# A change to a kernel

A Trainium2 kernel in raw Bass. Each change is traced through the code before it is run; then its result is given, and at the end why.

## The inputs

From the reference program:

~~~python
kernel_name = 'mk_gnn_preln_d4_gnn_r32_772ee2'
~~~

The reference program's inputs, by name, type and shape:

~~~text
x: float32 [3125, 96]
src: int32 [53125]
dst: int32 [53125]
edge_attr_4: float32 [53125, 4]
L0_gnn_W_in: float32 [96, 96]
L0_gnn_b_in: float32 [96]
L0_gnn_gcn_W: float32 [3, 96, 96]
L0_gnn_gcn_b: float32 [3, 96]
L0_gnn_W_out: float32 [96, 96]
L0_gnn_b_out: float32 [96]
L1_gnn_W_node: float32 [96, 96]
L1_gnn_b_node: float32 [96]
L1_gnn_g_node: float32 [96]
L1_gnn_beta_node: float32 [96]
L1_gnn_W_edge: float32 [4, 96]
L1_gnn_b_edge: float32 [96]
L1_gnn_g_edge: float32 [96]
L1_gnn_beta_edge: float32 [96]
L1_gnn_W_msg: float32 [288, 96]
L1_gnn_b_msg: float32 [96]
L1_gnn_g_msg: float32 [96]
L1_gnn_beta_msg: float32 [96]
L2_gnn_W: float32 [96, 96]
L2_gnn_att_src: float32 [96]
L2_gnn_att_dst: float32 [96]
L2_gnn_bias: float32 [96]
L3_gnn_Wl: float32 [96, 96]
L3_gnn_bl: float32 [96]
L3_gnn_Wr: float32 [96, 96]
L3_gnn_gamma: float32 [96]
L3_gnn_beta: float32 [96]
~~~

## The kernel

This version passes the check below. Parts that the changes do not touch are left out, as marked.

~~~python
import concourse.bass as bass
import numpy as np
from concourse import mybir
from contextlib import ExitStack
DT = mybir.dt
ALU = mybir.AluOpType
ACT = mybir.ActivationFunctionType
AX = mybir.AxisListType
N, E, D, DE = 3125, 53125, 96, 4
P = 125
B = N // P
T = E // P
W = 10
NWIN = -(-N // W)
NPAD = NWIN * W
U = 8
S = -(-(T + NWIN - 1) // U) * U
RING = 4
AHEAD = 3
SPAD = S + AHEAD
RC, RR = 5, T // 5
ROUND = 12582912.0
G = 5
NG = B // G
PB = [(b * 500, min(500, N - b * 500)) for b in range(7)]
DST = PB[-1:] + PB[:-1]
# ... lines 27 to 33 stand in the diff
def build_program(nc, x, dst_tiles, src_tiles, dst_lanes, dst_runs, src_runs, edge_attr_T, weights_T,
                  weights_msg_edge, edge_W, edge_cols, bias_rows, out):
    fp32, fp16, bf16, i32, i16, u32 = DT.float32, DT.float16, DT.bfloat16, DT.int32, DT.int16, DT.uint32
    ctx = ExitStack()
    with ctx:
        def sb(name, shape, dt):
            return ctx.enter_context(nc.sbuf_tensor(name, shape, dt))
        def sem(name):
            return ctx.enter_context(nc.semaphore(name))
        def carver(region):
            at = [0]
            def take(lanes, words):
                piece = region[0:lanes, at[0]:at[0] + words]
                at[0] += words
                assert at[0] <= region.shape[1], at[0]
                return piece
# ... lines 50 to 56 left out
        CT = sb("counts_T", [P, B, NPAD], fp16)
        CT_words = CT[:, :, :].rearrange("p b n -> p (b n)").bitcast(fp32)
        NWORDS = B * NPAD // 2
        CT_own = [CT[:, :, :].rearrange("p b n -> p (b n)")[:, 0:(B - 1) * (NPAD + P)].rearrange("p (b w) -> p b w", b=B - 1)[:, :, 0:P],
                  CT[:, B - 1:B, (B - 1) * P:B * P]]
        SETUP = 12600
        POOL_ZEROS, DVE_ZEROS = 5600, 4400
        X = sb("X", [P, B, D], fp32)
        AR = sb("arena", [128, 9125], fp32)
        ident = sb("ident", [P, P], fp32)
        identb = sb("identb", [P, P], bf16)
        ones = sb("ones", [P, P], fp32)
        iota_w = sb("iota_w", [P, B * W], i16)
        WT = sb("weights", [D + 1, 8, D], fp32)
        ROWS = sb("node_row_params", [P, 4, D], fp32)
# ... lines 72 to 74 left out
        lnm = sb("lnm", [P, B], fp32)
# ... lines 76 to 82 left out
        take = carver(CT_words[:, NWORDS - SETUP:NWORDS])
# ... lines 84 to 94 left out
        take = carver(AR)
# ... lines 96 to 110 left out
        take = carver(below_words)
# ... lines 112 to 114 left out
        iota_n = X[:, :, :].rearrange("p b c -> p (b c)").bitcast(i16)[:, 0:3126]
        take = carver(AR)
        ea = take(DE + 1, 2 * G * P).rearrange("p (s w) -> p s w", s=2)
        RE = take(D, 2 * G * P).rearrange("p (s w) -> p s w", s=2)
        squares = take(P, G * P)
        SO, Dr = (take(P, 2 * G * D).rearrange("p (s k c) -> p s k c", s=2, k=G) for _ in range(2))
# ... lines 121 to 128 left out
        src_idx = take(P, 4 * G).bitcast(i32).rearrange("p (s k) -> p s k", s=4)
        turn = take(1, 1)
        msq = same[:, 0:D]
        dst_sb = QB[:, :, :, :].rearrange("p s k c -> p (s k c)")[:, 0:T].bitcast(i32)
        tail_hot = [AR[0:P, w:w + P] for w in [*range(2400, 2400 + 4 * P, P), *range(3605, 3605 + 11 * P, P),
                                               *range(5150, 5150 + 10 * P, P)]]
# ... lines 135 to 149 stand in the diff
        dst_first = sb("dst_first", [P, 1], i32)
        H = AR[0:P, 0:2400].rearrange("p (b c) -> p b c", c=D)
        SPL = AR[0:P, 2400:4800].bitcast(fp16).rearrange("p (s b c) -> p s b c", s=2, c=D)
        take = carver(AR[:, 4800:6000])
        top_spread = take(P, P)
        maxima = take(P, len(PB))
        top, half_scale, unscale = take(P, 1), take(P, 1), take(P, 1)
        dinv_unscaled = take(P, B)
        Y = AR[0:P, 2400:4800].rearrange("p (b c) -> p b c", c=D)
        TB = AR[0:D + 1, 6000:9125]
        TMP = [AR[0:P, 6000 + n0:6000 + n0 + nn // P * D].rearrange("p (b c) -> p b c", c=D) for n0, nn in PB]
        PS = ctx.enter_context(nc.psum_tensor("PS", [128, 4096], fp32))
        PT = [PS[:, 1024 * k:1024 * k + 640].rearrange("p (k c) -> p k c", c=128) for k in range(2)]
        PO = [PS[:, 2048 + 1024 * k:2048 + 1024 * k + 640].rearrange("p (k c) -> p k c", c=128) for k in range(2)]
        psR = [PS[0:P, 1024 * k:1024 * k + 640].rearrange("p (k c) -> p k c", c=128)[:, :, 0:D] for k in (1, 2)]
# ... lines 165 to 180 stand in the diff
        attr_ones, ld_attr, sq_read, sq_total = sem("attr_ones"), sem("ld_attr"), sem("sq_read"), sem("sq_total")
        ea_ones, stat_pre, feat_free, stat_sums = sem("ea_ones"), sem("stat_pre"), sem("feat_free"), sem("stat_sums")
        edge_shift, edge_const, edge_const_psum, ld_e = sem("edge_shift"), sem("edge_const"), sem("edge_const_psum"), sem("ld_e")
        ld_ea = [sem(f"ld_ea{k}") for k in range(2)]
        ld_idx = [sem(f"ld_idx{k}") for k in range(4)]
        ld_d = [sem(f"ld_d{k}") for k in range(2)]
        st_s = [sem(f"st_s{k}") for k in range(2)]
        rows_here = [sem(f"rows_here{k}") for k in range(4)]
        pq_ready, p_stored, q_stored, q_first, d_scattered = (
            sem("pq_ready"), sem("p_stored"), sem("q_stored"), sem("q_first"), sem("d_scattered"))
        pre_psum, pre_relu, src_in, z_ready, q_step, s_step, y_done, sq_done, sq_summed, rpart_psum = (
            sem("pre_psum"), sem("pre_relu"), sem("src_in"), sem("z_ready"), sem("q_step"), sem("s_step"), sem("y_done"),
            sem("sq_done"), sem("sq_summed"), sem("rpart_psum"))
        last_idx, last_here, tails_hot, lanes_iota = sem("last_idx"), sem("last_here"), sem("tails_hot"), sem("lanes_iota")
        ld_dst, ld_last, node_part_done, layer_done = sem("ld_dst"), sem("ld_last"), sem("node_part_done"), sem("layer_done")
        def reach(eng, s, v):
            if not isinstance(v, int) or v > 0:
                eng.wait_ge(s, v)
        def chunks(eng, body):
            for c in range(5):
                body(0, c)
            with eng.Fori(0, (NCH - 9) // 4) as it:
                for c in range(5, 9):
                    body(it, c)
            for c in range(5, 9):
                body((NCH - 9) // 4, c)
        def ring(it, c, n):
# ... lines 208 to 222 stand in the diff
        step_rows, step_cols, tile_tables, step_tables, step_tables_used = (
            sem("step_rows"), sem("step_cols"), sem("tile_tables"), sem("step_tables"), sem("step_tables_used"))
        runs_below, runs_below_sum, run_rows_known, runs_counted = (
            sem("runs_below"), sem("runs_below_sum"), sem("run_rows_known"), sem("runs_counted"))
        run_rows_here = [sem(f"run_rows_here{k}") for k in range(2)]
        left_dist, left_hot = sem("left_dist"), sem("left_hot")
        onehots, step_counts, counts_added = sem("onehots"), sem("step_counts"), sem("counts_added")
        h_ready, hT_psum, hT_sbuf = sem("h_ready"), sem("hT_psum"), sem("hT_sbuf")
        prod_psum, prod_used = sem("prod_psum"), sem("prod_used")
        top_ready = sem("top_ready")
        split_ready, agg_psum, agg_sbuf = sem("split_ready"), sem("agg_psum"), sem("agg_sbuf")
        var_ready, std_ready = sem("var_ready"), sem("std_ready")
        y_ready, bn_sum = sem("y_ready"), sem("bn_sum")
        tb_ones = sem("tb_ones")
        out_ready, stored = sem("out_ready"), sem("stored")
        block = ctx.enter_context(nc.Block())
        @block.sync
        def _(sp):
# ... lines 241 to 244 left out
            with nc.allow_non_contiguous_dma(reason="the last dst of each run"):
# ... lines 246 to 250 left out
            sp.dma_start(X[:, :, :], x.rearrange("(b p) c -> p b c", p=P)).then_inc(ld_x, 16)
            for k, row in enumerate((11, 12, 13, 4)):
                sp.dma_start(ROWS[:, k, :], bias_rows[row:row + 1, :].to_broadcast([P, D])).then_inc(ld_p, 16)
# ... lines 254 to 257 left out
            def load_attr(i):
                sp.dma_start(attr[0:DE, :], edge_attr_T[:, bass.ds(i * (G * P), G * P)]).then_inc(ld_attr, 16)
                sp.dma_start(F_runs[:, bass.ds(i * G, G), :], zeros.rearrange("p (k c) -> p k c", k=G)).then_inc(d_zero, 16)
# ... lines 261 to 268 left out
            for k in range(4):
                sp.dma_start(ROWS[:, k, :], bias_rows[14 + k:15 + k, :].to_broadcast([P, D])).then_inc(ld_p, 16)
# ... lines 271 to 275 left out
            def load_idx(it, c):
                slot, used = ring(it, c, 4)
                reach(sp, rows_here[slot], used * (16 * G))
                sp.dma_start(src_idx[:, slot, :], src_runs[:, bass.ds((it * 4 + c) * G, G)]).then_inc(ld_idx[slot], 16)
# ... lines 280 to 286 left out
            def load_attr_and_dst(it, c):
                slot, i = c % 2, it * 4 + c
                reach(sp, pre_psum, i - 1)
                sp.dma_start(ea[0:DE, slot, :], edge_attr_T[:, bass.ds(i * (G * P), G * P)]).then_inc(ld_ea[slot], 16)
# ... lines 291 to 295 left out
                sp.dma_start(Dr[:, slot, :, :], F_runs[:, bass.ds(i * G, G), :]).then_inc(ld_d[slot], 16)
            def store(it, c):
                i = it * 4 + c
                sp.wait_ge(s_step, i * G + G)
                sp.dma_start(S_runs[:, bass.ds(i * G, G), :], SO[:, c % 2, :, :]).then_inc(st_s[c % 2], 16)
# ... lines 301 to 312 left out
            for k, row in enumerate((18, 19, 20, 9)):
                sp.dma_start(ROWS[:, k, :], bias_rows[row:row + 1, :].to_broadcast([P, D])).then_inc(ld_p, 16)
            sp.wait_ge(layer_done, 3)
            for k in range(2):
                sp.dma_start(ROWS[:, k, :], bias_rows[21 + k:22 + k, :].to_broadcast([P, D])).then_inc(ld_p, 16)
# ... lines 318 to 323 left out
        def _(pool):
# ... lines 325 to 329 left out
            pool.memset(ident[:, :], 0.0).then_inc(pool_consts, 1)
            pool.memset(ones[:, :], 1.0).then_inc(pool_consts, 1)
# ... lines 332 to 336 left out
            pool.tensor_copy(identb[:, :], ident[:, :]).then_inc(pool_consts, 1)
# ... lines 338 to 341 left out
            for q in range(2):
                for b in range(B):
# ... lines 344 to 346 left out
                    pool.indirect_dma_start(out=run_ring[:, n % 2, :], out_offset=None, in_=dst_runs,
                                            in_offset=bass.IndirectOffsetOnAxis(ap=row_of[:, q, b:b + 1].bitcast(u32), axis=0)
# ... lines 349 to 351 left out
            for b in range(B):
                pool.indirect_dma_start(out=F_dram, out_offset=bass.IndirectOffsetOnAxis(ap=row_of[:, 0, b:b + 1].bitcast(u32), axis=0),
# ... lines 354 to 357 left out
            pool.indirect_dma_start(out=QB[:, 0, 0, :], out_offset=None, in_=Q_dram,
                                    in_offset=bass.IndirectOffsetOnAxis(ap=dst_first[:, :].bitcast(u32), axis=0)).then_inc(q_first, 16)
            pool.wait_ge(p_stored, 16)
            pool.wait_ge(pq_ready, 3)
            def gathers(it, c):
                (slot, used), i = ring(it, c, 4), it * 4 + c
                pool.wait_ge(ld_idx[slot], used * 16 + 16)
                reach(pool, s_step, (i - 3) * G)
                reach(pool, sq_done, i - 3)
                reach(pool, turns, i)
                pool.tensor_tensor(turn, node_id[0:1, 0:1], node_id[0:1, 0:1], ALU.add).then_inc(turns, 1)
                for k in range(G):
                    pool.indirect_dma_start(out=Z[:, slot, k, :], out_offset=None, in_=P_dram,
                                            in_offset=bass.IndirectOffsetOnAxis(ap=src_idx[:, slot, k:k + 1].bitcast(u32), axis=0)
                                            ).then_inc(rows_here[slot], 16)
            chunks(pool, gathers)
            pool.wait_ge(sq_summed, NCH)
            pool.iota(iota_f, pattern=[[1, P]], base=0, channel_multiplier=0,
                      allow_small_or_imprecise_dtypes=True).then_inc(lanes_iota, 1)
            for k in range(2):
                pool.wait_ge(st_s[k], 16 * (NCH // 2 + (k == 0)))
            pool.wait_ge(last_idx, 1)
            for b in range(B):
# ... lines 381 to 391 stand in the diff
            def link(ins):
                chain[0] += 1
                ins.then_inc(dve_chain, 1)
                dve.wait_ge(dve_chain, chain[0])
            def floor_div(out, in_, d):
                link(dve.tensor_scalar(out, in_, 1.0 / d, 0.5 / d - 0.5, ALU.mult, ALU.add))
                link(dve.tensor_scalar(out, out, ROUND, ROUND, ALU.add, ALU.subtract))
# ... lines 399 to 402 left out
            link(dve.tensor_tensor(r_d, r_w1, r_w0, ALU.subtract))
# ... lines 404 to 406 left out
            link(dve.tensor_tensor(r_o, r_cum, r_d, ALU.subtract))
# ... lines 408 to 410 left out
            dve.tensor_tensor(r_v, r_w0, r_o, ALU.subtract).then_inc(step_rows, 1)
# ... lines 412 to 434 left out
            HALF = S // 2
# ... lines 436 to 454 left out
            dve.engine_nop().then_inc(feat_free, 1)
            dve.wait_ge(counts_zero, 4)
            def onehot(slot, n):
                dve.tensor_scalar(onehotR[:, slot, :], iota_w[:, :], keyR[:, bass.ds(n, 1)], None, ALU.is_equal).then_inc(onehots, 1)
            for n in range(AHEAD):
                onehot(n, n)
            dve.engine_nop().then_inc(counts_added, RING)
            def count_adds(first, steps):
                _, win = nc.values_load_multi_w_load_instructions(
# ... lines 464 to 487 left out
            def over_blocks(v, nb=B):
                return v.unsqueeze(2).to_broadcast([P, nb, D])
            def over_nodes(v, nb=B):
                return v.to_broadcast([P, nb, D])
# ... lines 492 to 519 left out
            def blocks_of(k):
                n0, nn = PB[k]
# ... lines 522 to 526 left out
            def find_scale():
                link(dve.tensor_reduce(top, maxima, AX.X, ALU.max))
                dve.tensor_scalar(top_spread, ones[:, :], top, None, ALU.mult).then_inc(top_ready, 1)
                dve.wait_ge(prod_psum, n_prod[0] + 1)
                dve.tensor_reduce(top, PO[n_prod[0] % 2][0:P, 0, 0:P], AX.X, ALU.max).then_inc(prod_used, 1)
# ... lines 532 to 568 left out
            dve.tensor_tensor(tcol[:, D:D + 1], s_(1), s_(5), ALU.subtract).then_inc(edge_const, 1)
# ... lines 570 to 583 left out
            for l in range(3):
# ... lines 585 to 588 left out
                def conv(k, bl, nb, ps):
                    dve.tensor_tensor(TMP[k], ps, over_blocks(dinv_unscaled[:, bl], nb), ALU.mult).then_inc(prod_used, 1)
# ... lines 591 to 600 left out
            def to_x(bl, ps, g):
                dve.tensor_tensor(X[:, bl, :], ps, X[:, bl, :], ALU.add).then_inc(prod_used, 1)
# ... lines 603 to 605 left out
            dve.engine_nop().then_inc(layer_done, 1)
# ... lines 607 to 610 left out
            def sum_nodes(v, row):
                dve.tensor_reduce(row, v.rearrange("p b c -> p c b"), AX.X, ALU.add).then_inc(y_ready, 1)
                n_bn[0] += 1
                dve.wait_ge(bn_sum, n_bn[0])
            def batch_norm(v, square, gamma, beta, use, then=None):
# ... lines 616 to 621 left out
                dve.tensor_scalar(scale, PS[0:P, 0:D].unsqueeze(1), 1.0 / N, BN_EPS, ALU.mult, ALU.add).then_inc(var_ready, 1)
# ... lines 623 to 642 left out
            dve.tensor_copy(row_of[:, 1, :], lnm[:, :]).then_inc(last_idx, 1)
# ... lines 644 to 651 left out
            dve.engine_nop().then_inc(pq_ready, 1)
            products(copy_to(Y))
            dve.engine_nop().then_inc(pq_ready, 1)
            dve.wait_ge(p_stored, 16)
            products(relu_to_y)
            dve.engine_nop().then_inc(pq_ready, 1)
# ... lines 658 to 663 left out
            dve.engine_nop().then_inc(node_part_done, 1)
            def step_q(it, c, k):
                slot, i = c % 2, it * 4 + c
# ... lines 667 to 693 left out
            def edge_step(it, c):
                (slot, used), i, z = ring(it, c, 4), it * 4 + c, Z[:, c % 4, :, :]
                dve.wait_ge(rpart_psum, i + 1)
                dve.wait_ge(rows_here[slot], used * (16 * G) + 16 * G)
# ... lines 698 to 715 left out
            dve.tensor_reduce(scale, msg_sq.rearrange("p (k c) -> p c k", k=G), AX.X, ALU.add).then_inc(sq_read, 1)
# ... lines 717 to 728 left out
            link(dve.tensor_tensor(H, H, over_blocks(valid[:, :]), ALU.mult))
# ... lines 730 to 732 left out
            link(dve.tensor_copy(mean, PS[0:P, 0:D]))
            link(dve.tensor_scalar(bn_rows[:, :, :], bn_rows[:, :, :], 1.0 / E, None, ALU.mult))
            link(dve.tensor_tensor(msq, mean, mean, ALU.mult))
            link(dve.tensor_tensor(scale, scale, msq, ALU.subtract))
            dve.tensor_scalar(scale, scale, 0.0, BN_EPS, ALU.max, ALU.add).then_inc(var_ready, 1)
            rsqrt(scale)
            link(dve.tensor_tensor(scale, scale, ROWS[:, 2, :], ALU.mult))
            link(dve.tensor_tensor(msq, mean, scale, ALU.mult))
            link(dve.tensor_tensor(mean, ROWS[:, 3, :], msq, ALU.subtract))
            link(dve.tensor_tensor(H, H, over_nodes(bn_rows[:, 1:2, :]), ALU.mult))
            link(dve.tensor_tensor(X[:, :, :], X[:, :, :], H, ALU.add))
            link(dve.tensor_tensor(H, over_blocks(deg[:, :]), over_nodes(bn_rows[:, 0:1, :]), ALU.mult))
            link(dve.tensor_tensor(X[:, :, :], X[:, :, :], H, ALU.add))
            dve.engine_nop().then_inc(layer_done, 1)
# ... lines 747 to 749 left out
            for k in range(2):
                link(dve.tensor_tensor(W3[:, :], WT[0:D, 0, :], ROWS[0:D, k, :], ALU.mult))
                link(dve.tensor_reduce(ecols[:, k:k + 1], W3[:, :], AX.X, ALU.add))
            dve.engine_nop().then_inc(att_w, 1)
            def to_hs(bl, ps, g):
                logit_parts = PO[n_prod[0] % 2][0:P, :, D:D + 2]
                for k, col in enumerate((a_src, a_dst)):
                    dve.tensor_copy(col[:, bl], logit_parts[:, :, k:k + 1].rearrange("p b o -> p (b o)"))
                dve.tensor_copy(HS[:, bl, 0:D], ps).then_inc(prod_used, 1)
            products(to_hs)
            link(dve.memset(HS[:, :, D:D + 1], 1.0))
# ... lines 761 to 846 stand in the diff
            dve.engine_nop().then_inc(layer_done, 1)
            layer_norm(signal=False)
            split(LN_SCALE, False)
            dve.engine_nop().then_inc(h_ready, 1)
            link(dve.tensor_scalar(lnm[:, :], deg[:, :], 1.0, LN_SCALE, ALU.max, ALU.mult))
            link(dve.reciprocal(lnm[:, :], lnm[:, :]))
            def own_part(bl, ps, g):
                dve.tensor_tensor(H[:, bl, :], ps, over_nodes(ROWS[:, 3:4, :], G), ALU.add).then_inc(prod_used, 1)
            products(own_part)
            def mean_part(k, bl, nb, ps):
                dve.tensor_tensor(TMP[k], ps, over_blocks(lnm[:, bl], nb), ALU.mult).then_inc(prod_used, 1)
# ... lines 858 to 861 left out
            batch_norm(H, Y, ROWS[:, 0:1, :], ROWS[:, 1:2, :],
                       use=lambda bl: dve.scalar_tensor_tensor(X[:, bl, :], H[:, bl, :], 0.0, X[:, bl, :], ALU.max, ALU.add
                                                               ).then_inc(out_ready, 1))
        @block.tensor
        def _(pe):
            pe.wait_ge(step_rows, 1)
            pe.wait_ge(pool_consts, 9)
            for k, r in enumerate((5, 6, 7)):
                for c in range(RC):
                    last = pe.matmul(PS[0:RR, k * RC + c:k * RC + c + 1], rows[:, r, c * RR:(c + 1) * RR], ones[0:1, 0:1],
                                     start=True, stop=True)
            last.then_inc(step_cols, 1)
            pe.wait_ge(tile_tables, 1)
            HALF = S // 2
            for h in range(2):
                for q in range(4):
                    for c in range(RC):
                        last = pe.matmul(PS[0:P, (4 * h + q) * 512:(4 * h + q) * 512 + HALF], tq[:, q, c, :],
                                         sel[:, c, h * HALF:(h + 1) * HALF], start=(c == 0), stop=(c == RC - 1))
            last.then_inc(step_tables, 1)
            pe.wait_ge(runs_below, 1)
            pe.wait_ge(step_tables_used, 1)
            for q in range(2):
                for b in range(B):
                    last = pe.matmul(PS[0:P, q * B + b:q * B + b + 1], below[:, q, b * P:(b + 1) * P], ones_b, start=True, stop=True)
            last.then_inc(runs_below_sum, 1)
# ... lines 888 to 897 left out
            with pe.Fori(0, stats) as it:
                for j in range(U):
# ... lines 900 to 903 left out
                    if j < G:
                        last = pe.matmul(psF[:, j, :], eW[:, :], attr[:, j * P:(j + 1) * P], start=True, stop=True)
                    if j == G - 1:
                        last.then_inc(stat_pre, 1)
# ... lines 908 to 912 left out
            def transposes(grouped=False):
                pe.wait_ge(prod_used, n_prod[0]) if n_prod[0] else None
                for g in range(NG):
# ... lines 916 to 920 left out
                    for k in range(G):
                        last = pe.transpose(PT[n_t[0] % 2][0:D, k, 0:P], H[:, g * G + k, :], ident[:, :])
                    last.then_inc(hT_psum, 1)
                    n_t[0] += 1
                pe.wait_ge(hT_sbuf, n_t[0])
            def products(w, rows_in, more=None):
                for g in range(NG):
                    if n_prod[0] >= 2:
                        pe.wait_ge(prod_used, n_prod[0] - 1)
                    for k in range(G):
                        n0 = (g * G + k) * P
                        last = pe.matmul(PO[n_prod[0] % 2][0:P, k, 0:D], TB[0:rows_in, n0:n0 + P], WT[0:rows_in, w, :],
                                         start=True, stop=True)
                        if more is not None:
                            last = pe.matmul(PO[n_prod[0] % 2][0:P, k, D:D + 2], TB[0:D, n0:n0 + P], more, start=True, stop=True)
                    last.then_inc(prod_psum, 1)
                    n_prod[0] += 1
            def edge_sums(w):
                done = len(PB) * n_agg[0]
                n_agg[0] += 1
                def src_block(k, b, first=False, final=False):
                    n0, nn = PB[k]
                    for s in range(2):
                        last = pe.matmul(PS[0:D, 512 * (k % 4):512 * (k % 4) + nn],
# ... lines 945 to 948 left out
                def product(k):
                    n0, nn = PB[k]
                    pe.wait_ge(agg_sbuf, done + k + 1)
                    reach(pe, prod_used, n_prod[0] - 1)
                    for c in range(nn // P):
                        last = pe.matmul(PO[n_prod[0] % 2][0:P, c, 0:D], TB[0:D, n0 + c * P:n0 + (c + 1) * P], WT[0:D, w, :],
                                         start=True, stop=True)
                    last.then_inc(prod_psum, 1)
# ... lines 957 to 977 left out
            pe.matmul(PS[0:D + 1, 0:D], tcol, W3[:, :], start=True, stop=True).then_inc(edge_const_psum, 1)
# ... lines 979 to 981 left out
            for l in range(3):
                pe.wait_ge(top_ready, l + 1)
                reach(pe, prod_used, n_prod[0] - 1)
                pe.matmul(PO[n_prod[0] % 2][0:P, 0, 0:P], top_spread, ident[:, :], start=True, stop=True).then_inc(prod_psum, 1)
# ... lines 986 to 995 left out
            def sums_over_lanes(*rows):
                for r in rows:
                    n_bn[0] += 1
                    pe.wait_ge(y_ready, n_bn[0])
                    pe.matmul(PS[0:P, 0:D], ones[:, :], bn_rows[:, r, :], start=True, stop=True).then_inc(bn_sum, 1)
            sums_over_lanes(0, 1)
            pe.wait_ge(prod_used, n_prod[0])
            def pre(it, c):
                (slot, used), i = ring(it, c, 2), it * 4 + c
                pe.wait_ge(ld_ea[slot], used * 16 + 16)
                reach(pe, pre_relu, i)
                for k in range(G):
                    last = pe.matmul(psE[:, k, :], eW[:, :], ea[:, slot, k * P:(k + 1) * P], start=True, stop=True)
                last.then_inc(pre_psum, 1)
            def edge_step(it, c):
                i = it * 4 + c
                pe.wait_ge(pre_relu, i + 1)
                reach(pe, src_in, i - 1)
                for k in range(G):
                    last = pe.matmul(psR[c % 2][:, k, :], RE[:, c % 2, k * P:(k + 1) * P], W3[:, :], start=True, stop=True)
                last.then_inc(rpart_psum, 1)
# ... lines 1017 to 1021 left out
            pe.matmul(msg_sq, ones[:, :], sq_acc, start=True, stop=True).then_inc(sq_total, 1)
            pe.wait_ge(s_step, T)
            pe.wait_ge(sq_read, 1)
            for g in range(NG):
# ... lines 1026 to 1028 left out
                for k in range(G):
                    last = pe.matmul(PO[n_prod[0] % 2][0:P, k, 0:D], tail_hot[g * G + k], SO[:, 0, G - 1, :], start=True, stop=True)
                last.then_inc(prod_psum, 1)
                n_prod[0] += 1
            sums_over_lanes(0)
            transposes(grouped=True)
            pe.wait_ge(ld_w, 208)
            pe.wait_ge(att_w, 1)
            products(0, D, more=ecols[:, 0:2])
# ... lines 1038 to 1078 stand in the diff
            sums_over_lanes(0, 1)
        @block.scalar
        def _(act):
            n_t, n_prod, n_agg, n_var = [0], [0], [0], [0]
            def root(v):
                n_var[0] += 1
                act.wait_ge(var_ready, n_var[0])
                act.activation(v, v, ACT.Sqrt).then_inc(std_ready, 1)
            def transposes():
                if n_prod[0]:
                    act.wait_ge(prod_psum, n_prod[0])
                for g in range(NG):
                    act.wait_ge(hT_psum, n_t[0] + 1)
                    act.activation(TB[0:D, g * G * P:(g + 1) * G * P].rearrange("p (k n) -> p k n", k=G),
                                   PT[n_t[0] % 2][0:D, :, 0:P], ACT.Copy).then_inc(hT_sbuf, 1)
                    n_t[0] += 1
            def ones_row():
                act.activation(TB[D:D + 1, :], ones[D:D + 1, 0:1].to_broadcast([1, N]), ACT.Copy).then_inc(tb_ones, 1)
            def agg_out():
                for k, (n0, nn) in enumerate(PB):
                    act.wait_ge(agg_psum, n_agg[0] + 1)
                    act.activation(TB[0:D, n0:n0 + nn], PS[0:D, 512 * (k % 4):512 * (k % 4) + nn], ACT.Copy).then_inc(agg_sbuf, 1)
                    n_agg[0] += 1
            def left_onehots(it, h):
                reach(act, left_hot, it * 2 + (h - 1))
                js = range(4 * h, 4 * h + 4 - h)
                for j in js:
                    act.activation(dist[:, j, :], iota_w[:, 0:P], ACT.Abs, bias=keyL[:, bass.ds(it * U + j, 1)],
                                   scale=-1.0).then_inc(left_dist, 1)
                act.wait_ge(left_dist, it * (U - 1) + js[-1] + 1)
                reach(act, step_counts, it * U + 4 * (h - 1))
                act.activation(onehotL[:, js[0]:js[-1] + 1, :], dist[:, js[0]:js[-1] + 1, :], ACT.Relu,
                               bias=ones[:, 0:1], scale=-1.0).then_inc(left_hot, 1)
            def count_row(it, r):
                act.wait_ge(run_rows_here[r], it * 16 + 16)
                act.activation(run_ring[:, r, :], run_ring[:, r, :], ACT.Sign, bias=node_edge[:, bass.ds(it * 2 + r, 1)],
                               scale=-1.0, accum_out=counted[:, bass.ds(it * 2 + r, 1)]).then_inc(runs_counted, 1)
            act.wait_ge(run_rows_known, 1)
            act.activation(CT_words[:, NWORDS - SETUP + POOL_ZEROS:NWORDS - DVE_ZEROS],
                           ones[0:P, 0:1].to_broadcast([P, SETUP - POOL_ZEROS - DVE_ZEROS]), ACT.Copy, scale=0.0).then_inc(counts_zero, 1)
            act.wait_ge(runs_below_sum, 1)
            def feature_sum(i):
                act.wait_ge(stat_pre, i + 1)
                reach(act, stat_sums, i)
                act.activation(feat.rearrange("p (k n) -> p k n", k=G), psF, ACT.Relu,
                               accum_out=esum[:, 0, bass.ds(i, 1)]).then_inc(feat_free, 1)
            def feature_squares(i):
                act.wait_ge(feat_free, i + 2)
                if isinstance(i, int):
                    act.activation(ecols[:, 2:3], esum[:, 0, 0:1], ACT.Copy, scale=-1.0 / (G * P)).then_inc(edge_shift, 1)
                    act.wait_ge(edge_shift, 1)
                act.activation(feat_sq, feat, ACT.Square, bias=ecols[:, 2:3],
                               accum_out=esum[:, 1, bass.ds(i, 1)]).then_inc(stat_sums, 1)
# ... lines 1132 to 1168 left out
            def features(it, c):
                i = it * 4 + c
                act.wait_ge(pre_psum, i + 1)
                reach(act, rpart_psum, i - 1)
                if isinstance(i, int) and i == 1:
                    act.wait_ge(node_part_done, 1)
                act.activation(RE[:, c % 2, :].rearrange("p (k n) -> p k n", k=G), psE, ACT.Relu).then_inc(pre_relu, 1)
            def edge_step(it, c):
# ... lines 1177 to 1180 left out
                act.activation(y, y, ACT.Relu).then_inc(y_done, 1)
                act.wait_ge(y_done, i + 1)
                reach(act, sq_summed, i)
                act.activation(Y2, y, ACT.Square).then_inc(sq_done, 1)
            features(0, 0)
            chunks(act, edge_step)
            root(bn_rows[:, 1, :])
            n_prod[0] += NG
# ... lines 1189 to 1223 stand in the diff
            n_prod[0] += NG
            agg_out()
            n_prod[0] += len(PB)
            root(bn_rows[:, 1:2, :])
def layout(i):
    def c(a):
# ... lines 1230 to 1232 left out
    weights = [i["L0_gnn_W_in"].T, *(i[gcn + "W"][k].T for k in range(3)), i["L0_gnn_W_out"].T, i["L1_gnn_W_node"],
               i["L1_gnn_W_msg"][0:D], i["L1_gnn_W_msg"][D:2 * D], i["L2_gnn_W"], i["L3_gnn_Wr"].T, i["L3_gnn_Wl"].T]
    rows = [i["L0_gnn_b_in"], zeros, zeros, zeros, i["L0_gnn_b_out"], i["L1_gnn_b_node"], zeros, i["L1_gnn_b_msg"],
            zeros, i["L3_gnn_bl"], zeros, *i[gcn + "b"],
            *(i["L1_gnn_" + k] for k in ("g_node", "beta_node", "g_msg", "beta_msg")),
            *(i["L2_gnn_" + k] for k in ("att_src", "att_dst", "bias")), i["L3_gnn_gamma"], i["L3_gnn_beta"]]
    return dict(x=c(i["x"]), dst_tiles=c(i["dst"].reshape(T, P)), src_tiles=c(i["src"].reshape(T, P)),
# ... lines 1240 to 1242 left out
                weights_T=c(np.stack(weights)), weights_msg_edge=c(i["L1_gnn_W_msg"][2 * D:]),
# ... lines 1244 to 1255 left out
~~~

## The check

Each version is built for the chip and then run in the instruction-level simulator with its race detector on. The run must end, and the outputs must be finite and agree with the reference within bounds. A version can fail by a data race, a semaphore race, a deadlock, NaN or inf, wrong values, a read of memory that it has not written, or a refusal by the build. The simulator fills memory that was never written with NaN and refuses most reads of bytes that still belong to an earlier tile.

## Change 1, to the kernel above

~~~diff
--- before.py
+++ after.py
@@ -27,7 +27,11 @@
 NCH = T // G
 LN_EPS = 1e-5
 BN_EPS = 1e-5
-LOGIT_BOUND = 40.0
+WEIGHT_BOUND = 1.0e30
+STEPS = [(k, i) for k in range(len(DST)) for i in range(B)]
+LEAD = 8
+SLOTS = 6
+ESLOTS = 3
 NEG_SLOPE, SOFTMAX_EPS = 0.2, 1e-16
 EXPONENT = 0x7F800000
 LN_SCALE = 4096.0
@@ -135,15 +139,15 @@
         TAILS = AR[0:P, 6450:8850].rearrange("p (b c) -> p b c", c=D)
         take = carver(AR)
         HS = take(P, B * (D + 1)).rearrange("p (b c) -> p b c", b=B)
-        acc = take(P, 2 * 500).rearrange("p (s n) -> p s n", s=2)
-        att = take(P, 5 * 500).rearrange("p (s n) -> p s n", s=5)
-        bend = take(P, 2 * 500).rearrange("p (s n) -> p s n", s=2)
-        diag = take(P, 2 * 4 * P).rearrange("p (r c n) -> p r c n", r=2, c=4)
+        acc = take(P, 500)
+        att = take(P, SLOTS * 500).rearrange("p (s n) -> p s n", s=SLOTS)
+        dst_rows = take(P, 4 * 500).rearrange("p (s r n) -> p s r n", s=2, r=2)
         OX = take(P, 4 * D).rearrange("p (c d) -> p c d", c=4)
-        a_src_bend, a_src_key = take(P, B), take(P, B)
+        outF = take(D + 1, 500)
+        a_src_abs, a_src_lin, a_src_key = take(P, B), take(P, B), take(P, B)
         ends = take(P, 2)
         span, inv_span = take(P, 1), take(P, 1)
-        cmax, cm, dst_bend = (take(P, B) for _ in range(3))
+        cmax, dst_lin, dst_abs = (take(P, B) for _ in range(3))
         deg = sb("deg", [P, B], fp32)
         valid = sb("valid", [P, B], fp32)
         a_src, a_dst = valid[:, :], dinv[:, :]
@@ -165,16 +169,19 @@
         psE = PT[0][0:D, :, 0:P]
         msg_sq = PS[0:P, 3072:3072 + G * D]
         psF = PS[0:D, 2048:2688].rearrange("p (k c) -> p k c", c=128)[:, :, 0:P]
-        PSA = PS[0:P, 1024:1536].rearrange("p (c n) -> p c n", c=4)
-        att_rows = [[PS[0:P, 512 * (3 + 2 * k + r):512 * (3 + 2 * k + r) + 512] for r in range(2)] for k in range(2)]
-        PSO = [PS[0:P, 512 * k:512 * k + 512].rearrange("p (c n) -> p c n", c=4) for k in range(2)]
+        PSO = [PS[0:D + 1, 512 * k:512 * k + 512] for k in range(2)]
+        EXPS = [PS[0:P, 512 * k:512 * k + 512] for k in range(2, 5)]
+        side = PS[0:P, 2560:3072]
+        lin_row, abs_row = PS[0:P, 3072:3584], PS[0:P, 3584:4096]
+        PSA = lin_row.rearrange("p (c n) -> p c n", c=4)
+        outT = abs_row.rearrange("p (c n) -> p c n", c=4)
         att_w = sem("att_w")
         ends_ready, ends_psum = sem("ends_ready"), sem("ends_psum")
-        att_added, att_bounded = sem("att_added"), sem("att_bounded")
-        max_step, acc_T, diag_ready, row_psum = (
-            sem("max_step"), sem("acc_T"), sem("diag_ready"), sem("row_psum"))
-        att_cols, bend_done, exp_done, w_done, att_psum = (
-            sem("att_cols"), sem("bend_done"), sem("exp_done"), sem("w_done"), sem("att_psum"))
+        att_cols, max_step, acc_T, terms_ready, row_psum, row_sbuf = (
+            sem("att_cols"), sem("max_step"), sem("acc_T"), sem("terms_ready"), sem("row_psum"), sem("row_sbuf"))
+        abs_done, att_added, exp_done, w_done, att_psum = (
+            sem("abs_done"), sem("att_added"), sem("exp_done"), sem("w_done"), sem("att_psum"))
+        out_sbuf, out_T, out_read = sem("out_sbuf"), sem("out_T"), sem("out_read")
         turns = sem("turns")
         ox_ready, tanh_done = sem("ox_ready"), sem("tanh_done")
         d_zero, zeros_set = sem("d_zero"), sem("zeros_set")
@@ -208,15 +215,6 @@
             return c % n, it * (4 // n) + c // n
         def before(it, c, end=NCH):
             return not isinstance(it, int) or 4 * it + c < end
-        def src_blocks(eng, body, last=True):
-            for i in range(5):
-                body(i, i)
-            with eng.Fori(0, (B - 5) // 10 - (not last)) as it:
-                for j in range(5, 15):
-                    body(it * 10 + j, j % 10)
-            if not last:
-                for i in range(B - 10, B - 1):
-                    body(i, i % 10)
         ld_edges, ld_rows, ld_w, ld_x, ld_p = sem("ld_edges"), sem("ld_rows"), sem("ld_w"), sem("ld_x"), sem("ld_p")
         pool_consts, counts_zero = sem("pool_consts"), sem("counts_zero")
         dve_chain = sem("dve_chain")
@@ -381,11 +379,13 @@
                 pool.indirect_dma_start(out=H[:, b, :], out_offset=None, in_=S_dram,
                                         in_offset=bass.IndirectOffsetOnAxis(ap=row_of[:, 1, b:b + 1].bitcast(u32), axis=0)
                                         ).then_inc(last_here, 16)
-            for k, (n0, nn) in enumerate(DST):
-                def add_bend(i, c):
-                    pool.wait_ge(bend_done, i + (B * k + 1))
-                    pool.tensor_tensor(att[:, c % 5, 0:nn], att[:, c % 5, 0:nn], bend[:, c % 2, 0:nn], ALU.add).then_inc(att_added, 1)
-                src_blocks(pool, add_bend)
+            for j, (k, i) in enumerate(STEPS):
+                nn = DST[k][1]
+                v = att[:, j % SLOTS, 0:nn]
+                if i == 0:
+                    pool.wait_ge(row_sbuf, 2 * k + 2)
+                pool.wait_ge(abs_done, j + 1)
+                pool.tensor_tensor(v, v, dst_rows[:, k % 2, 0, 0:nn], ALU.add).then_inc(att_added, 1)
         @block.vector
         def _(dve):
             chain = [0]
@@ -761,86 +761,76 @@
             link(dve.tensor_reduce(ends[:, 0:1], a_src, AX.X, ALU.max))
             link(dve.tensor_reduce(ends[:, 1:2], a_src, AX.X, ALU.min))
             link(dve.tensor_scalar(ends[:, 1:2], ends[:, 1:2], -1.0, None, ALU.mult))
-            for r in range(2):
-                dve.tensor_scalar(diag[:, 0, r, :], ident[:, :], ends[:, r:r + 1], None, ALU.mult).then_inc(ends_ready, 1)
-            link(dve.tensor_scalar(a_src_bend, a_src, NEG_SLOPE - 1.0, None, ALU.mult))
+            dve.engine_nop().then_inc(ends_ready, 1)
+            link(dve.tensor_scalar(a_src_abs, a_src, 0.5 - 0.5 * NEG_SLOPE, None, ALU.mult))
+            link(dve.tensor_scalar(a_src_lin, a_src, 0.5 + 0.5 * NEG_SLOPE, None, ALU.mult))
+            link(dve.tensor_scalar(dst_abs, a_dst, 0.5 - 0.5 * NEG_SLOPE, None, ALU.mult))
             dve.wait_ge(ends_psum, 1)
-            link(dve.tensor_reduce(ends, att_rows[0][0][:, 0:2 * P].rearrange("p (r n) -> p r n", r=2), AX.X, ALU.max))
+            link(dve.tensor_reduce(ends, lin_row[:, 0:2 * P].rearrange("p (r n) -> p r n", r=2), AX.X, ALU.max))
             link(dve.tensor_tensor(span, ends[:, 0:1], ends[:, 1:2], ALU.add))
             link(dve.tensor_scalar(span, span, 4.0, 1.0e-30, ALU.mult, ALU.max))
             link(dve.reciprocal(inv_span, span))
             link(dve.tensor_scalar(a_src_key, a_src, ends[:, 1:2], inv_span, ALU.add, ALU.mult))
             dve.tensor_scalar(a_src_key, a_src_key, 0.5, None, ALU.add).then_inc(att_cols, 1)
             dve.wait_ge(att_cols, 1)
-            def greatest(k, i, c):
-                (n0, nn), side = DST[k], acc[:, k % 2, 0:DST[k][1]].unsqueeze(1)
-                counts, key = CT[:, bass.ds(i, 1), n0:n0 + nn], a_src_key[:, bass.ds(i, 1)]
-                if isinstance(i, int) and i == 0:
-                    reach(dve, acc_T, k - 1)
-                    dve.tensor_scalar(side, counts, key, None, ALU.min).then_inc(max_step, 1)
-                else:
-                    dve.wait_ge(max_step, i + B * k)
-                    dve.scalar_tensor_tensor(side, counts, key, side, ALU.min, ALU.max).then_inc(max_step, 1)
+            def greatest(j):
+                k, i = STEPS[j]
+                n0, nn = DST[k]
+                counts, key = CT[:, i, n0:n0 + nn], a_src_key[:, i:i + 1]
+                reach(dve, max_step, j)
+                if i == 0:
+                    dve.tensor_scalar(side[:, 0:nn], counts, key, None, ALU.min).then_inc(max_step, 1)
+                    return
+                if i == B - 1:
+                    reach(dve, acc_T, k)
+                dve.scalar_tensor_tensor(acc[:, 0:nn] if i == B - 1 else side[:, 0:nn], counts, key, side[:, 0:nn],
+                                         ALU.min, ALU.max).then_inc(max_step, 1)
             def dst_terms(k):
                 n0, nn = DST[k]
                 nc_, bl = nn // P, slice(n0 // P, (n0 + nn) // P)
-                top = cmax[:, 0:nc_]
-                def diagonals(r, col):
-                    for c in range(nc_):
-                        dve.tensor_scalar(diag[:, r, c, :], ident[:, :], col[:, c:c + 1], None, ALU.mult).then_inc(diag_ready, 1)
-                link(dve.tensor_scalar(dst_bend[:, 0:nc_], a_dst[:, bl], NEG_SLOPE - 1.0, None, ALU.mult))
-                reach(dve, row_psum, 2 * k)
-                diagonals(1, dst_bend)
+                top = cmax[:, bl]
                 dve.wait_ge(acc_T, k + 1)
                 link(dve.tensor_reduce(top, PSA[:, 0:nc_, 0:P], AX.X, ALU.max))
                 link(dve.tensor_scalar(top, top, 0.5, span, ALU.subtract, ALU.mult))
                 link(dve.scalar_tensor_tensor(top, top, ends[:, 1:2], a_dst[:, bl], ALU.subtract, ALU.add))
                 link(dve.scalar_tensor_tensor(top, top, NEG_SLOPE, top, ALU.mult, ALU.max))
-                link(dve.tensor_tensor(cm[:, 0:nc_], a_dst[:, bl], top, ALU.subtract))
-                diagonals(0, cm)
-            def step_of(k):
+                dve.scalar_tensor_tensor(dst_lin[:, bl], a_dst[:, bl], 0.5 + 0.5 * NEG_SLOPE, top, ALU.mult, ALU.subtract
+                                         ).then_inc(terms_ready, 1)
+            def weights(j):
+                k, i = STEPS[j]
                 n0, nn = DST[k]
-                def bounded(i, c):
-                    v = att[:, c % 5, 0:nn]
-                    dve.wait_ge(att_added, i + (B * k + 1))
-                    dve.tensor_scalar(v, v, LOGIT_BOUND, None, ALU.min).then_inc(att_bounded, 1)
-                def weights(i, c):
-                    w = att[:, c % 5, 0:nn].unsqueeze(1)
-                    dve.wait_ge(exp_done, i + (B * k + 1))
-                    dve.tensor_tensor(w, w, CT[:, bass.ds(i, 1), n0:n0 + nn], ALU.mult).then_inc(w_done, 1)
-                def step(i, c):
-                    if k + 1 < len(DST):
-                        greatest(k + 1, i, c)
-                    if not isinstance(i, int) or i >= 3:
-                        weights(i - 3, c - 3)
-                    if not isinstance(i, int) or i >= 1:
-                        bounded(i - 1, c - 1)
-                return step, weights, bounded
+                dve.wait_ge(exp_done, j + 1)
+                dve.scalar_tensor_tensor(att[:, j % SLOTS, 0:nn], EXPS[j % ESLOTS][:, 0:nn], WEIGHT_BOUND, CT[:, i, n0:n0 + nn],
+                                         ALU.min, ALU.mult).then_inc(w_done, 1)
+            def normalized(k):
+                nc_ = DST[k][1] // P
+                dve.wait_ge(out_T, k + 1)
+                link(dve.tensor_scalar(lnm[:, 0:nc_], outT[:, 0:nc_, D:D + 1].rearrange("p k o -> p (k o)"), SOFTMAX_EPS, None, ALU.add))
+                link(dve.reciprocal(lnm[:, 0:nc_], lnm[:, 0:nc_]))
+                dve.tensor_tensor(OX[:, 0:nc_, :], outT[:, 0:nc_, 0:D], over_blocks(lnm[:, 0:nc_], nc_), ALU.mult).then_inc(out_read, 1)
+                dve.wait_ge(out_read, k + 1)
+                dve.tensor_tensor(OX[:, 0:nc_, :], OX[:, 0:nc_, :], over_nodes(ROWS[:, 2:3, :], nc_), ALU.add).then_inc(ox_ready, 1)
             def add_attention(k):
                 n0, nn = DST[k]
                 bl = slice(n0 // P, (n0 + nn) // P)
                 dve.wait_ge(tanh_done, k + 1)
                 link(dve.tensor_tensor(X[:, bl, :], X[:, bl, :], OX[:, 0:nn // P, :], ALU.add))
-            src_blocks(dve, lambda i, c: greatest(0, i, c))
+            for j in range(B):
+                greatest(j)
             dst_terms(0)
-            for k, (n0, nn) in enumerate(DST):
-                nc_, bl = nn // P, slice(n0 // P, (n0 + nn) // P)
-                step, weights, bounded = step_of(k)
-                src_blocks(dve, step)
-                weights(B - 3, B - 3)
-                bounded(B - 1, B - 1)
-                if k + 1 < len(DST):
+            for j in range(B, B + LEAD):
+                greatest(j)
+            for j, (k, i) in enumerate(STEPS):
+                if j + B + LEAD < len(STEPS):
+                    greatest(j + B + LEAD)
+                weights(j)
+                if i == B - LEAD + 1 and k + 1 < len(DST):
                     dst_terms(k + 1)
-                for i in range(B - 2, B):
-                    weights(i, i)
-                if k:
+                if k and i == 10:
+                    normalized(k - 1)
+                if k and i == 14:
                     add_attention(k - 1)
-                dve.wait_ge(att_psum, B * (k + 1))
-                sums = PSO[k % 2]
-                link(dve.tensor_scalar(lnm[:, 0:nc_], sums[:, 0:nc_, D:D + 1].rearrange("p k o -> p (k o)"), SOFTMAX_EPS, None, ALU.add))
-                link(dve.reciprocal(lnm[:, 0:nc_], lnm[:, 0:nc_]))
-                link(dve.tensor_tensor(OX[:, 0:nc_, :], sums[:, 0:nc_, 0:D], over_blocks(lnm[:, 0:nc_], nc_), ALU.mult))
-                dve.tensor_tensor(OX[:, 0:nc_, :], OX[:, 0:nc_, :], over_nodes(ROWS[:, 2:3, :], nc_), ALU.add).then_inc(ox_ready, 1)
+            normalized(len(DST) - 1)
             add_attention(len(DST) - 1)
             for own in CT_own:
                 link(dve.tensor_tensor(own, own, identb[:, :].unsqueeze(1).to_broadcast([P, own.shape[1], P]), ALU.subtract))
@@ -1038,41 +1028,47 @@
             pe.wait_ge(prod_used, n_prod[0])
             def transposed_max(k):
                 pe.wait_ge(max_step, B * (k + 1))
+                reach(pe, row_sbuf, 2 * k)
                 for c in range(DST[k][1] // P):
-                    last = pe.transpose(PSA[:, c, 0:P], acc[:, k % 2, c * P:(c + 1) * P], ident[:, :])
+                    last = pe.transpose(PSA[:, c, 0:P], acc[:, c * P:(c + 1) * P], ident[:, :])
                 last.then_inc(acc_T, 1)
-            def dst_rows(k):
-                nn, before_k = DST[k][1], sum(n for _, n in DST[:k]) // P
-                for n, r in enumerate((1, 0)):
-                    pe.wait_ge(diag_ready, 2 * before_k + (n + 1) * nn // P)
-                    pe.matmul(att_rows[k % 2][r][:, 0:nn], ones[:, :], diag[:, r, 0:nn // P, :].rearrange("p c n -> p (c n)"),
-                              start=True, stop=True).then_inc(row_psum, 1)
-            pe.wait_ge(ends_ready, 2)
-            pe.matmul(att_rows[0][0][:, 0:2 * P], ones[:, :], diag[:, 0, 0:2, :].rearrange("p c n -> p (c n)"),
-                      start=True, stop=True).then_inc(ends_psum, 1)
+            def over_lanes(out, col):
+                return pe.matmul(out, col.to_broadcast([P, P]), ident[:, :], start=True, stop=True)
+            def dst_terms_rows(k):
+                n0, nn = DST[k]
+                reach(pe, out_read, k - 1)
+                pe.wait_ge(terms_ready, k + 1)
+                for row, col in ((abs_row, dst_abs), (lin_row, dst_lin)):
+                    for c in range(nn // P):
+                        last = over_lanes(row[:, c * P:(c + 1) * P], col[:, n0 // P + c:n0 // P + c + 1])
+                    last.then_inc(row_psum, 1)
+            def out_transposed(k):
+                pe.wait_ge(out_sbuf, k + 1)
+                reach(pe, row_sbuf, 2 * min(k + 2, len(DST)))
+                for c in range(DST[k][1] // P):
+                    last = pe.transpose(outT[:, c, 0:D + 1], outF[:, c * P:(c + 1) * P], ident[0:D + 1, 0:D + 1])
+                last.then_inc(out_T, 1)
+            pe.wait_ge(ends_ready, 1)
+            for r in range(2):
+                last = over_lanes(lin_row[:, r * P:(r + 1) * P], ends[:, r:r + 1])
+            last.then_inc(ends_psum, 1)
             transposed_max(0)
-            dst_rows(0)
-            for k, (n0, nn) in enumerate(DST):
-                nc_ = nn // P
-                reach(pe, ox_ready, k - 1)
-                def weighted(i, slot):
-                    if isinstance(i, int) and k + 1 < len(DST):
-                        if i == B - 3:
-                            transposed_max(k + 1)
-                        if i == B - 2:
-                            dst_rows(k + 1)
-                    pe.wait_ge(w_done, i + (B * k + 1))
-                    for c in range(nc_):
-                        last = pe.matmul(PSO[k % 2][:, c, 0:D + 1], att[:, slot % 5, c * P:(c + 1) * P],
-                                         HS[:, bass.ds(i, 1), :].rearrange("p o c -> p (o c)"),
-                                         start=isinstance(i, int) and i + c == 0, stop=False)
-                    last.then_inc(att_psum, 1)
-                src_blocks(pe, weighted, last=False)
-                pe.wait_ge(w_done, B * (k + 1))
-                for c in range(nc_):
-                    last = pe.matmul(PSO[k % 2][:, c, 0:D + 1], att[:, (B - 1) % 5, c * P:(c + 1) * P], HS[:, B - 1, :],
-                                     start=False, stop=c == nc_ - 1)
-                last.then_inc(att_psum, 1)
+            dst_terms_rows(0)
+            for j, (k, i) in enumerate(STEPS):
+                nn = DST[k][1]
+                if i == 0:
+                    reach(pe, out_sbuf, k - 1)
+                pe.wait_ge(w_done, j + 1)
+                pe.matmul(PSO[k % 2][:, 0:nn], HS[:, i, :], att[:, j % SLOTS, 0:nn], start=i == 0, stop=i == B - 1
+                          ).then_inc(att_psum, 1)
+                if k and i == 6:
+                    out_transposed(k - 1)
+                if k + 1 < len(DST):
+                    if i == B - LEAD - 1:
+                        transposed_max(k + 1)
+                    if i == B - LEAD + 1:
+                        dst_terms_rows(k + 1)
+            out_transposed(len(DST) - 1)
             transposes()
             products(1, D)
             edge_sums(2)
@@ -1189,35 +1185,51 @@
             root(lnv[:, :])
             transposes()
             n_prod[0] += NG
-            def step_of(k):
+            def rows_to_sbuf(k):
                 nn = DST[k][1]
-                def exponent(i, c):
-                    act.wait_ge(att_bounded, i + (B * k + 1))
-                    act.activation(att[:, c % 5, 0:nn], att[:, c % 5, 0:nn], ACT.Exp).then_inc(exp_done, 1)
-                def step(i, c):
-                    if isinstance(i, int) and i == 0:
-                        act.wait_ge(row_psum, 2 * k + 2)
-                    reach(act, att_psum, i + (B * k - 4))
-                    act.activation(att[:, c % 5, 0:nn], att_rows[k % 2][0][:, 0:nn], ACT.Identity, bias=a_src[:, bass.ds(i, 1)])
-                    reach(act, att_added, i + (B * k - 1))
-                    act.activation(bend[:, c % 2, 0:nn], att_rows[k % 2][1][:, 0:nn], ACT.Relu,
-                                   bias=a_src_bend[:, bass.ds(i, 1)]).then_inc(bend_done, 1)
-                    if not isinstance(i, int) or i >= 2:
-                        exponent(i - 2, c - 2)
-                return step, exponent
+                reach(act, att_added, B * (k - 1))
+                for n, (r, row) in enumerate(((1, abs_row), (0, lin_row))):
+                    act.wait_ge(row_psum, 2 * k + n + 1)
+                    act.activation(dst_rows[:, k % 2, r, 0:nn], row[:, 0:nn], ACT.Copy).then_inc(row_sbuf, 1)
+            def magnitudes(j):
+                k, i = STEPS[j]
+                nn = DST[k][1]
+                if i == 0:
+                    act.wait_ge(row_sbuf, 2 * k + 2)
+                reach(act, att_psum, j + 1 - SLOTS)
+                act.activation(att[:, j % SLOTS, 0:nn], dst_rows[:, k % 2, 1, 0:nn], ACT.Abs, bias=a_src_abs[:, i:i + 1]
+                               ).then_inc(abs_done, 1)
+            def exponent(j):
+                k, i = STEPS[j]
+                nn = DST[k][1]
+                act.wait_ge(att_added, j + 1)
+                reach(act, w_done, j + 1 - ESLOTS)
+                act.activation(EXPS[j % ESLOTS][:, 0:nn], att[:, j % SLOTS, 0:nn], ACT.Exp, bias=a_src_lin[:, i:i + 1]
+                               ).then_inc(exp_done, 1)
+            def out_to_sbuf(k):
+                nn = DST[k][1]
+                act.wait_ge(att_psum, B * (k + 1))
+                reach(act, out_T, k)
+                act.activation(outF[:, 0:nn], PSO[k % 2][:, 0:nn], ACT.Copy).then_inc(out_sbuf, 1)
             def tanh_of(k):
                 act.wait_ge(ox_ready, k + 1)
                 ox = OX[:, 0:DST[k][1] // P, :]
                 act.activation(ox, ox, ACT.Tanh).then_inc(tanh_done, 1)
             act.wait_ge(att_cols, 1)
-            for k, (n0, nn) in enumerate(DST):
-                nc_ = nn // P
-                step, exponent = step_of(k)
-                src_blocks(act, step)
-                for i in range(B - 2, B):
-                    exponent(i, i)
-                if k:
+            rows_to_sbuf(0)
+            magnitudes(0)
+            magnitudes(1)
+            for j, (k, i) in enumerate(STEPS):
+                if j + 2 < len(STEPS):
+                    if i == B - 2:
+                        rows_to_sbuf(k + 1)
+                    magnitudes(j + 2)
+                exponent(j)
+                if k and i == 7:
+                    out_to_sbuf(k - 1)
+                if k and i == 13:
                     tanh_of(k - 1)
+            out_to_sbuf(len(DST) - 1)
             tanh_of(len(DST) - 1)
             root(lnv[:, :])
             transposes()
~~~

### Trace

1. The hunks, in order.
- Constants: `LOGIT_BOUND` goes; `WEIGHT_BOUND`, `STEPS` (7 groups x 25 = 175), `LEAD` 8, `SLOTS` 6 and `ESLOTS` 3 come.
- Arena: `acc` drops to one slot and `att` has six. `dst_rows`, `outF`, `a_src_abs`, `a_src_lin`, `dst_lin` and `dst_abs` are new; `bend` and `diag` go.
- PSUM: `PSO` is banks 0 and 1, `EXPS` 2 to 4, `side` 5, `lin_row`/`PSA` 6, `abs_row`/`outT` 7. Semaphores are renamed.
- `src_blocks` is removed.
- Pool adds `dst_rows` to `att`.
- Vector: `greatest`, `dst_terms`, `weights` and `normalized` become one software pipeline.
- Tensor: `over_lanes`, transposed output, one matmul per step.
- Scalar: `rows_to_sbuf`, `magnitudes`, `exponent`, `out_to_sbuf`.

2. Does the arena hold? HS 2425, acc to 2925, att to 5925, dst_rows to 7925, OX to 8309, outF to 8809, three columns of 25 to 8884, ends to 8886, span pair to 8888, three more to 8963. The limit is 9125 words. `TB` (6000:9125) overlaps several pieces, but `a_src_abs` and the others are written after `products(to_hs)` has consumed every product. `dst_rows` is written after `act.wait_ge(att_cols, 1)`, later still.

3. Are the operands legal? `greatest` has `counts` in SBUF and `side` in PSUM, so one PSUM tensor input. `weights` has `EXPS` in PSUM and `CT` in SBUF. `OX` is formed from `outT` and `lnm`, again one. PSUM outputs are fp32. Pool's add touches `att` and `dst_rows` only, both SBUF. The matmul `PSO[k % 2][:, 0:nn]` takes HS[:, i, :] [125, 97] and att [125, nn], giving 97 partitions and at most 500 columns, one bank. `out_transposed` takes [97,125] with a 97x97 identity into [125,97]. `over_lanes` gives out[m,n] = col[n]; its stationary operand has a zero step. The Trainium skill names the partition-step rule for dim 0 only, and this step is in a later dim.

4. Opening handshakes. `ends_ready` reaches 1 after linked writes. PE writes lin_row[:, 0:250] and the Vector engine reduces it after `ends_psum`. Then `transposed_max(0)` waits max_step 25, which follows that reduce, so bank 6 is free. `dst_terms(0)` waits acc_T 1 and reads PSA column block 0 (nn=125, nc_=1, bl=24:25). Its last op raises terms_ready to 1. `dst_terms_rows(0)` waits that, writes bank 7, then bank 6; row_psum becomes 1, then 2. The increment sits on the last matmul of each row, and PE matmuls complete in order.

5. Is `side`/`acc` safe across groups? `reach(dve, max_step, j)` precedes each step, so the same-engine read after write is covered. `acc` is written only at i=24, with `reach(dve, acc_T, k)`. For k=1, index 49 is issued at loop j=16 and needs acc_T 1, already given. For k=2, index 74 at j=41 needs acc_T 2, from `transposed_max(1)` at PE step (0,16). That one waits max_step 50, which the Vector engine posts at j=16 before weights(16). Last: index 174 at j=141 needs acc_T 6, from PE step (4,16). No cycle.

6. Ring slots. At j=6 `magnitudes` waits att_psum 1, so matmul 0 has read slot 0. The Pool add waits abs_done j+1, `exponent` waits att_added j+1, `weights` waits exp_done j+1 and only then rewrites the slot. EXPS at j=3 waits w_done 1; middle j=100 waits 98, meaning weights(97), the last reader of bank index 1. The Scalar write and the Vector read are thus always on different banks or ordered.

7. Do `dst_rows` and banks 6 and 7 turn over safely? `rows_to_sbuf(k+1)` waits att_added 25k, so Pool is done with group k-1, and abs_done for that group is implied. `magnitudes` and Pool wait row_sbuf 2k+2 at i=0. `transposed_max(k+1)` waits row_sbuf 2(k+1), both copies of group k done. `out_transposed(k-1)`, at PE step (k,6), waits row_sbuf 2(k+1) before touching bank 7. `dst_terms_rows(k+1)` waits out_read k, and normalized(k-1) posts exactly the k-th. The last call uses min(8,7)=7, so 14, and row_sbuf ends at 14.

8. Can outT be overwritten before it is read at the end? out_transposed(5) is at PE (6,6), read in normalized(5) at Vector (6,10). out_transposed(6) waits out_sbuf 7, which needs att_psum 175, so weights(174), later on the Vector queue than `dve.wait_ge(out_read, 6)`. Ordered.

9. Deadlock within group k=1. PE after matmul i=6 waits out_sbuf 1. Scalar posts it at i=7 after magnitudes(i=9), which needs att_psum through i=3, and exponent(7), which needs weights through i=4. Both are available. Vector at i=10 waits out_T 1 after weights(10). exponent(10) follows magnitudes(12), which needs matmul i=6, issued before PE blocks. Vector i=14 waits tanh_done 1, posted at Scalar i=13 after ox_ready 1 from Vector i=10. Scalar i=23 waits row_psum 5 and 6 from PE i=18, which needs terms_ready 3 from Vector i=18, which needs acc_T 3 from PE i=16. All go forward.

10. PSO reuse: group 2 waits out_sbuf 1 before start=True in bank 0. One group per bank, so `first_mm` clears nobody else's bits. outF reuse waits out_T k.

11. Arithmetic: slope 0.2 gives 0.4|s+d| + 0.6(s+d) - top, the leaky logit less its maximum. `dst_lin` carries 0.6d - top and the bias 0.6s. Non-edges could be large; `ALU.min` with 1e30 comes before multiplication by count 0, so even an infinite Exp result becomes 0. An infinity would need a logit about 88 above a destination's maximum; the inputs are not printed, and such a spread looks unlikely. The sum column is at least about 1.

12. After the loop: PE `transposes()` reuses banks 0 to 3. out_sbuf 7 and w_done 175 have been waited for by PE. Bank 7's final read precedes the later layer norm on the Vector queue; the wait in `transposes` is among left-out lines. Whether removed names survive in left-out lines is not visible; every printed use is gone. Three more semaphores are a small addition.

13. No fault stands. The riskiest new access is the sharing of bank 7 between `abs_row` and `outT`, closed by `reach(pe, row_sbuf, 2 * min(k + 2, len(DST)))` and `reach(pe, out_read, k - 1)`. The remaining doubt is an infinite intermediate or the zero-step stationary operand. The forecast is a pass.

Verdict before the run: it passes the check (chance of passing: 86 in 100).

### Result

The version passed the check. It also gave the right result on a Trainium2 chip.

## Why change 1 passed

A near version failed with a data race:

~~~text
RaceCondition: Single-core race (core 0)
WRITE(PS) without proper synchronization with prior op READ(PS) which is DVE instruction #3220, but this WRITE is only synchronized with DVE instructions through #3218.
[cut]
~~~

From that version to this one:

~~~diff
--- before.py
+++ after.py
@@ -778,4 +778,5 @@
                 n0, nn = DST[k]
                 counts, key = CT[:, i, n0:n0 + nn], a_src_key[:, i:i + 1]
+                reach(dve, max_step, j)
                 if i == 0:
                     dve.tensor_scalar(side[:, 0:nn], counts, key, None, ALU.min).then_inc(max_step, 1)
@@ -783,5 +784,4 @@
                 if i == B - 1:
                     reach(dve, acc_T, k)
-                dve.wait_ge(max_step, j)
                 dve.scalar_tensor_tensor(acc[:, 0:nn] if i == B - 1 else side[:, 0:nn], counts, key, side[:, 0:nn],
                                          ALU.min, ALU.max).then_inc(max_step, 1)
~~~

The easiest place to break is the turn of a group on bank 5. At `i == B - 1`, `greatest` reads `side` and writes `acc`. The next call has `i == 0` and overwrites `side`. `reach(dve, max_step, j)` stands above the `i == 0` branch, so that write waits for the read's increment.

The near version had only `dve.wait_ge(max_step, j)` after the branch's `return`, so first steps waited for nothing. `greatest(25)` was still covered, because `dst_terms(0)` waits `acc_T` 1, which needs `max_step` 25. The first open case is `greatest(50)`. The queue there runs `greatest(48)`, `weights(15)`, `greatest(49)`, `weights(16)`, `greatest(50)`. `greatest(49)` had waited for count 49, so order was known only through `greatest(48)`.

The message fits: the read is #3220, synchronization ends at #3218, and one instruction lies between. The pair is likely `greatest(49)` reading and `greatest(50)` writing; the message names only the read's number.

The deciding rule comes from the message: the checker wants a Vector write ordered by a wait after an earlier Vector read of the same PSUM bytes. The skill pages measure same-engine read-after-write hazards, not this write-after-read. The near version on a chip: not run.

The trace in hindsight. Step 5 decided it, by "`reach(dve, max_step, j)` precedes each step", but it drew only read-after-write cover from the line. The write-after-read on `side` at `i == 0`, where the near version failed, was left unstated, and step 13 ranked bank 7 above it. The recounts hold: arena 8963 of 9125, index 49 at loop 16, 174 at loop 141, `row_sbuf` ending at 14, three added semaphores. The pass settles the zero-step stationary operand of step 3 and, for these inputs, the infinity doubt of step 11. Step 12 rested partly on left-out lines; the run shows no fault there.

To carry over. When a Vector loop reuses one PSUM buffer across groups, check that the first step of each group, which only overwrites, also waits for the last read of the previous group. A wait placed below an early `return` does not cover it.
